# Two normalised residual layers: a routed operator mixture, then a convolution

A Trainium2 kernel in raw Bass, and a series of changes to it. Each change is traced through the code, then its result is given.

For each image, layer 0 normalises `image`, splits it into float16 HI and LO halves in `norm`, and mixes identity, 3x3 convolution, dilated convolution and average pooling by routed per-pixel weights. Layer 1 normalises the result again, convolves it and adds the residual. The sync engine loads images and copies row windows from `norm` into the two buffers `wins`. The tensor engine does the matmuls into PSUM, the scalar engine normalises and evacuates, the vector engine routes and combines, and GpSimd forms the base and pooling terms and the residual. All buffers are fixed, so counted semaphores, several of them started above zero, order their uses across and within engines.

## The inputs

The reference program's inputs, by name, type and shape:

~~~text
x: float32 [16, 32, 256, 256]
L0_conv_gw1: float32 [64, 32]
L0_conv_gb1: float32 [64]
L0_conv_gw2: float32 [4, 64]
L0_conv_gb2: float32 [4]
L0_conv_sw: float32 [4, 32]
L0_conv_sb: float32 [4]
L0_conv_k1: float32 [32, 32, 3, 3]
L0_conv_kb1: float32 [32]
L0_conv_k2: float32 [32, 32, 3, 3]
L0_conv_kb2: float32 [32]
L1_conv_weight: float32 [32, 32, 3, 3]
L1_conv_bias: float32 [32]
~~~

## The kernel

This version passes the check below.

~~~python
from contextlib import ExitStack
import numpy as np
import concourse.bass as bass
from concourse import mybir
F32 = mybir.dt.float32
F16 = mybir.dt.float16
ALU = mybir.AluOpType
ACT = mybir.ActivationFunctionType
P = 128
C = 32
B4 = P // C
N_OPS = 4
QU = 4
QT = 2
TU = QU // QT
PADW = 2
CENTRE, HALO, UPPER, LOWER = range(4)
HI, LO = 0, 1
X_SCALE = 16.0
W_SCALE = 32.0
PROB_SCALE = 1024.0
PRODUCTS = ((HI, HI), (LO, HI), (HI, LO))
GN_EPS = 1e-5
def vertical_taps():
    return [(k, b, k - b) for k in range(B4) for b in range(2) if 0 <= k - b <= 2]
def dilated_centre_taps():
    return [(k, b, (k - b) // 2 + 1) for k in range(B4) for b in range(B4) if (k - b) in (-2, 0, 2)]
def dilated_halo_taps():
    return [(k, k, 0 if k < 2 else 2) for k in range(B4)]
def build(nc, x, gw1t, gb1, gw2t, gb2, sb_, swt, k1t, kb1, k2t, kb2, l1t, l1b, avg, ident, select, vpool, out):
    NS, _, NQ, W = x.shape
    NU = NQ // QU
    NI = NU // 2
    NT = NU * TU
    HID = gw1t.shape[1]
    WP = W + 2 * PADW
    HALVES = W // P
    XCOLS = HALVES * QU * B4
    TF = QT * W
    FULL_COPIES, CONV_COPIES = 7, 4
    with ExitStack() as ctx:
        def sb(name, shape, dt=F32):
            return ctx.enter_context(nc.sbuf_tensor(name, shape, dt))
        def pb(name, shape, dt=F32):
            return ctx.enter_context(nc.psum_tensor(name, shape, dt))
        def sem(name):
            return ctx.enter_context(nc.semaphore(name))
        image = sb("image", [P, NQ, W])
        norm = sb("norm", [P, NQ + 2, 2, WP], F16)
        wins = [sb(f"wins{j}", [P, 4, QU, 2, WP], F16) for j in range(2)]
        router_w = [sb(f"router_w{n}", [P, QT, W]) for n in range(N_OPS)]
        xn = [sb(f"xn{t}", [P, QT, W]) for t in range(2)]
        vsum = sb("vsum", [P, QT, W + 2])
        pool_p = [sb(f"pool_p{t}", [P, QT, W]) for t in range(2)]
        base = [sb(f"base{t}", [P, QT, W]) for t in range(2)]
        prod = sb("prod", [P, QT, W])
        scaled = sb("scaled", [P, QT, W])
        w_v1 = sb("w_v1", [P, 3, 2, 2 * C], F16)
        w_l1 = sb("w_l1", [P, 3, 2, 2 * C], F16)
        w_dc = sb("w_dc", [P, 3, 2, P], F16)
        w_dh = sb("w_dh", [P, 3, 2, P], F16)
        w_sw = sb("w_sw", [P, 2, B4 * N_OPS], F16)
        w_pool = sb("w_pool", [P, 2 * C], F16)
        sel = sb("sel", [P, QU, N_OPS, P], F16)
        idn = sb("idn", [P, P], F16)
        avg_sb = sb("avg_sb", [P, P])
        gw1_sb = sb("gw1_sb", [P, HID])
        gb1_sb = sb("gb1_sb", [HID, 1])
        gw2_sb = sb("gw2_sb", [HID, N_OPS])
        gb2_sb = sb("gb2_sb", [P, N_OPS])
        sb_sb = sb("sb_sb", [P, N_OPS])
        biases = sb("biases", [P, 3])
        kbs = sb("kbs", [P, 2])
        bst = sb("bst", [P, NT, 6])
        mv = sb("mv", [P, 2])
        st = sb("st", [P, 16])
        D_, V2, VE, SD, R_, T1, T2, GN_, MG = (st[:, k:k + 1] for k in range(9))
        coef = [sb(f"coef{k}", [P, 4]) for k in range(2)]
        hid = sb("hid", [HID, 1])
        hid_rep = sb("hid_rep", [HID, P])
        rbias = sb("rbias", [P, N_OPS])
        logit = sb("logit", [P, N_OPS, XCOLS])
        beats1 = sb("beats1", [P, N_OPS + 1, XCOLS])
        beats2 = sb("beats2", [P, N_OPS + 2, XCOLS])
        beats3 = sb("beats3", [P, N_OPS + 3, XCOLS])
        diff1 = sb("diff1", [P, N_OPS, XCOLS])
        diff2 = sb("diff2", [P, N_OPS, XCOLS])
        top = sb("top", [P, 2, XCOLS])
        expo = sb("expo", [P, N_OPS, XCOLS])
        rden = sb("rden", [P, XCOLS])
        w_px = sb("w_px", [P, 2, QU, N_OPS, B4 * HALVES], F16)
        w_row = sb("w_row", [P, W], F16)
        p_v1 = [pb(f"p_v1_{t}", [P, QT, W]) for t in range(2)]
        p_dil = [pb(f"p_dil_{t}", [P, QT, W]) for t in range(2)]
        p_pool = pb("p_pool", [P, QT, W])
        p_w = [pb(f"p_w{j}", [P, QT, W]) for j in range(2)]
        p_misc = pb("p_misc", [P, 512])
        p_logit = p_misc[:, 0:XCOLS * N_OPS].rearrange("p (x n) -> p x n", n=N_OPS)
        p_logit_qh = p_misc[:, 0:XCOLS * N_OPS].rearrange("p (q b h n) -> p q h b n", q=QU, b=B4, n=N_OPS)
        p_stat = p_misc[:, 160:176]
        p_tr = p_misc[:, 256:256 + W // 2].bitcast(F16)
        consts_in = sem("consts_in")
        stage_zero = sem("stage_zero")
        taps_in = sem("taps_in")
        split_w = sem("split_w")
        gate_ready = sem("gate_ready")
        set_up = sem("set_up")
        init_step = sem("init_step")
        x_in = sem("x_in")
        wins_in = [sem(f"wins_in{j}") for j in range(2)]
        out_st = [sem(f"out_st{t}") for t in range(2)]
        stats_step = sem("stats_step")
        mean_in = sem("mean_in")
        stat_sum = sem("stat_sum")
        sq_in = sem("sq_in")
        sq_done = sem("sq_done")
        hid_done = sem("hid_done")
        coef_ready = sem("coef_ready")
        bst_step = sem("bst_step")
        split_step = sem("split_step")
        hi_ready = sem("hi_ready")
        lo_ready = sem("lo_ready")
        logits_ready = sem("logits_ready")
        router_step = sem("router_step")
        exp_in = sem("exp_in")
        exp_done = sem("exp_done")
        probs_ready = sem("probs_ready")
        tr_ready = sem("tr_ready")
        w_row_ready = sem("w_row_ready")
        pool_psum = sem("pool_psum")
        vsum_ready = sem("vsum_ready")
        hsum_step = sem("hsum_step")
        pw_ready = sem("pw_ready")
        router_w_ready = sem("router_w_ready")
        xn_ready = sem("xn_ready")
        w0_used = sem("w0_used")
        base_step = sem("base_step")
        base_ready = sem("base_ready")
        pool_ready = sem("pool_ready")
        v1_psum = sem("v1_psum")
        dil_psum = sem("dil_psum")
        conv_free = sem("conv_free")
        comb_step = sem("comb_step")
        comb_done = sem("comb_done")
        l1_psum = sem("l1_psum")
        l1_evac = sem("l1_evac")
        out_ready = sem("out_ready")
        flat = wins[0][:].rearrange("p a q h w -> p (a q h w)").bitcast(F32)
        widths = (3 * 2 * C, 3 * 2 * C, 3 * P, 3 * P, B4 * N_OPS)
        starts = [sum(widths[:k]) for k in range(len(widths) + 1)]
        stage_v1, stage_l1, stage_dc, stage_dh = (
            flat[:, starts[k]:starts[k + 1]].rearrange("p (a m) -> p a m", a=3) for k in range(4))
        stage_sw = flat[:, starts[4]:starts[5]]
        STAGED = [(stage_v1, [w_v1[:, :, p_, :] for p_ in (HI, LO)]), (stage_l1, [w_l1[:, :, p_, :] for p_ in (HI, LO)]),
                  (stage_dc, [w_dc[:, :, p_, :] for p_ in (HI, LO)]), (stage_dh, [w_dh[:, :, p_, :] for p_ in (HI, LO)]),
                  (stage_sw, [w_sw[:, p_, :] for p_ in (HI, LO)])]
        N_TAPS = 2 * len(vertical_taps()) + len(dilated_centre_taps()) + len(dilated_halo_taps()) + B4
        small = [(avg_sb[:], avg), (idn[:], ident), (sel[:].rearrange("p q n m -> p (q n m)"), select),
                 (w_pool[:], vpool), (gb1_sb[:], gb1), (gw2_sb[:], gw2t), (gb2_sb[:], gb2), (sb_sb[:], sb_),
                 (biases[:, 0:1], kb1), (biases[:, 1:2], kb2), (biases[:, 2:3], l1b)]
        small += [(gw1_sb[C * b:C * b + C, :], gw1t) for b in range(B4)]
        block = ctx.enter_context(nc.Block())
        def unit(n, u):
            return n * NU + u
        def tile(n, u, t):
            return n * NT + u * TU + t
        def wins_count(n, layer, i):
            per_image = NI * 16 * (FULL_COPIES + CONV_COPIES)
            return n * per_image + (layer * NI * FULL_COPIES + i * (CONV_COPIES if layer else FULL_COPIES)) * 16
        def steps(eng, body, first, last):
            if last - first == 1:
                body(first)
            elif last > first:
                with eng.Fori(first, last) as i:
                    body(i)
        def images(eng, body):
            if NS > 2:
                with eng.Fori(0, NS - 1) as n:
                    body(n, False)
            elif NS == 2:
                body(0, False)
            body(NS - 1, True)
        def held(eng, count):
            if not isinstance(count, int):
                eng.compute_val(count)
            return count
        def q_tile(u, t):
            return bass.ds(u * QU + t * QT, QT)
        class Order:
            def __init__(self, eng, s, calls, per):
                self.eng, self.s, self.start, self.per, self.k = eng, s, calls * per, per, 0
            def mark(self, ins):
                self.k += 1
                return ins.then_inc(self.s, 1)
            def wait(self):
                self.eng.wait_ge(self.s, self.start + self.k)
            def close(self):
                assert self.k == self.per, (self.k, self.per)
        @block.sync
        def _(sp):
            def load_x(n, i):
                q = bass.ds(i * 2 * QU, 2 * QU)
                sp.dma_start(image[:, q, :], x[n, :, q, :] if isinstance(n, int) else
                             x[bass.ds(n, 1), :, q, :].rearrange("a p q w -> (a p) q w")).then_inc(x_in, 16)
            for dst, src in small:
                sp.dma_start(dst, src).then_inc(consts_in, 16)
            sp.wait_ge(stage_zero, 1)
            for k, b, kh in vertical_taps():
                rows, cols = slice(C * k, C * k + C), slice(C * b, C * b + C)
                sp.dma_start(stage_v1[rows, :, cols], k1t[:, kh, :, :]).then_inc(taps_in, 16)
                sp.dma_start(stage_l1[rows, :, cols], l1t[:, kh, :, :]).then_inc(taps_in, 16)
            for stage, taps in ((stage_dc, dilated_centre_taps()), (stage_dh, dilated_halo_taps())):
                for k, b, kh in taps:
                    sp.dma_start(stage[C * k:C * k + C, :, C * b:C * b + C], k2t[:, kh, :, :]).then_inc(taps_in, 16)
            for b in range(B4):
                sp.dma_start(stage_sw[C * b:C * b + C, N_OPS * b:N_OPS * b + N_OPS], swt).then_inc(taps_in, 16)
            for i in range(NI):
                if i:
                    sp.wait_ge(x_in, 16 * i)
                load_x(0, i)
            sp.wait_ge(set_up, 1)
            def window_copies(n, layer, i, j, end):
                u = 2 * i + j
                split = held(sp, n * 2 * NT + layer * NT + (NT if end else (u + 2) * TU))
                dil_done = held(sp, 2 + (n + 1) * NT if layer else tile(n, u, 0))
                l1_done = held(sp, tile(n, u, 0) if layer else 2 + n * NT)
                sp.wait_ge(dil_psum, dil_done)
                sp.wait_ge(l1_psum, l1_done)
                sp.wait_ge(hi_ready, split)
                sp.wait_ge(lo_ready, split)
                before, here, after = (bass.ds(u * QU + d, QU) for d in range(3))
                def copy(kind, dst, src, q):
                    sp.dma_start(wins[j][dst, kind, :, :, :], norm[src, q, :, :]).then_inc(wins_in[j], 16)
                if layer == 0:
                    copy(CENTRE, slice(0, P), slice(0, P), here)
                copy(UPPER, slice(0, C), slice(3 * C, P), before)
                copy(UPPER, slice(C, P), slice(0, 3 * C), here)
                copy(LOWER, slice(0, 3 * C), slice(C, P), here)
                copy(LOWER, slice(3 * C, P), slice(0, C), after)
                if layer == 0:
                    copy(HALO, slice(0, 2 * C), slice(2 * C, P), before)
                    copy(HALO, slice(2 * C, P), slice(0, 2 * C), after)
            def image_body(n, last):
                def step0(i, end=False):
                    window_copies(n, 0, i, 0, False)
                    window_copies(n, 0, i, 1, end)
                steps(sp, step0, 0, NI - 1)
                step0(NI - 1, True)
                def step1(i, first=False, end=False):
                    window_copies(n, 1, i, 0, False)
                    window_copies(n, 1, i, 1, end)
                    if not first and not last:
                        next_x(i - 1)
                def next_x(i):
                    outputs_made = held(sp, 2 + tile(n, 2 * i + 2, 0))
                    loaded = held(sp, (n * NI + i + NI) * 16)
                    sp.wait_ge(out_ready, outputs_made)
                    sp.wait_ge(x_in, loaded)
                    load_x(n + 1, i)
                step1(0, first=True)
                steps(sp, step1, 1, NI - 1)
                step1(NI - 1, end=True)
                if not last:
                    next_x(NI - 1)
            images(sp, image_body)
        @block.vector
        def _(dve):
            for s_, k in ((conv_free, 2), (comb_done, 2)):
                dve.sem_inc(s_, k)
            nc.vector.memset(flat[:, 0:starts[-1]], 0.0).then_inc(stage_zero, 1)
            init = Order(dve, init_step, 0, 22)
            init.mark(nc.vector.memset(norm[:, 0, :, :], 0.0))
            init.mark(nc.vector.memset(norm[:, NQ + 1, :, :], 0.0))
            init.mark(nc.vector.memset(norm[:, 1:NQ + 1, :, 0:PADW], 0.0))
            init.mark(nc.vector.memset(norm[:, 1:NQ + 1, :, PADW + W:WP], 0.0))
            init.mark(nc.vector.memset(vsum[:, :, 0:1], 0.0))
            init.mark(nc.vector.memset(vsum[:, :, W + 1:W + 2], 0.0))
            init.mark(nc.vector.memset(beats1[:], 0.0))
            init.mark(nc.vector.memset(beats2[:], 0.0))
            for m, v in enumerate((2.0, 0.0, 0.0, 0.0, -1.0, 0.0, 1.0)):
                init.mark(nc.vector.memset(beats3[:, m, :], v))
            dve.wait_ge(taps_in, 16 * N_TAPS)
            dve.wait_ge(consts_in, 16 * len(small))
            for src, _ in STAGED:
                init.mark(nc.vector.tensor_scalar(src, src, W_SCALE, None, ALU.mult))
            init.wait()
            for src, dst in STAGED:
                nc.vector.tensor_copy(dst[HI], src).then_inc(split_w, 1)
            dve.wait_ge(split_w, len(STAGED))
            for src, dst in STAGED:
                nc.vector.tensor_tensor(dst[LO], src, dst[HI], ALU.subtract).then_inc(split_w, 1)
            init.mark(nc.vector.tensor_scalar(kbs[:], biases[:, 0:2], X_SCALE * W_SCALE, None, ALU.mult))
            init.mark(nc.vector.tensor_tensor(sb_sb[:], sb_sb[:], gb2_sb[:], ALU.add))
            dve.wait_ge(split_w, 2 * len(STAGED))
            init.wait()
            nc.vector.memset(rden[:], 0.0).then_inc(set_up, 1)
            init.close()
            def tile_stats(u, t):
                nc.vector.bn_stats(bst[:, bass.ds(u * TU + t, 1), :].rearrange("p a s -> p (a s)"),
                                   image[:, q_tile(u, t), :].rearrange("p q w -> p (q w)")).then_inc(bst_step, 1)
            def x_stats(n, i):
                dve.wait_ge(x_in, (n * NI + i + 1) * 16)
                for j in range(2):
                    for t in range(TU):
                        tile_stats(2 * i + j, t)
            def finish_stats(n, layer):
                s = Order(dve, stats_step, n * 2 + layer, 8)
                dve.wait_ge(bst_step, n * 2 * NT + layer * NT + NT)
                c = coef[layer]
                nc.vector.memset(T1, 0.0)
                nc.vector.bn_aggr(mv[:], bst[:].rearrange("p a s -> p (a s)")).then_inc(mean_in, 1)
                dve.wait_ge(mean_in, n * 2 + layer + 1)
                dve.wait_ge(stat_sum, n * 6 + layer * 4 + 1)
                s.mark(nc.vector.tensor_copy(MG, p_stat[:, 0:1]))
                s.wait()
                s.mark(nc.vector.tensor_tensor(D_, mv[:, 0:1], MG, ALU.subtract))
                s.wait()
                nc.vector.scalar_tensor_tensor(V2, D_, D_, mv[:, 1:2], ALU.mult, ALU.add).then_inc(sq_in, 1)
                dve.wait_ge(stat_sum, n * 6 + layer * 4 + 2)
                nc.vector.tensor_scalar(VE, p_stat[:, 1:2], GN_EPS, None, ALU.add).then_inc(sq_in, 1)
                dve.wait_ge(sq_done, n * 2 + layer + 1)
                s.mark(nc.vector.reciprocal(R_, SD))
                s.wait()
                s.mark(nc.vector.scalar_tensor_tensor(T1, R_, R_, VE, ALU.mult, ALU.mult))
                s.wait()
                s.mark(nc.vector.tensor_scalar(T2, T1, -0.5, 1.5, ALU.mult, ALU.add))
                s.wait()
                s.mark(nc.vector.tensor_tensor(c[:, 0:1], R_, T2, ALU.mult))
                s.wait()
                s.mark(nc.vector.scalar_tensor_tensor(c[:, 1:2], MG, -1.0, c[:, 0:1], ALU.mult, ALU.mult))
                s.mark(nc.vector.tensor_tensor(GN_, D_, c[:, 0:1], ALU.mult))
                s.wait()
                nc.vector.tensor_scalar(c[:, 2:4], c[:, 0:2], X_SCALE, None, ALU.mult).then_inc(coef_ready, 1)
                s.close()
            def gate(n):
                dve.wait_ge(hid_done, n + 1)
                nc.vector.tensor_copy(hid_rep[:], hid[:].to_broadcast([HID, P])).then_inc(sq_in, 1)
                dve.wait_ge(stat_sum, n * 6 + 4)
                nc.vector.tensor_tensor(rbias[:], p_stat[:, 4:8], sb_sb[:], ALU.add).then_inc(gate_ready, 1)
            def split_unit(n, layer, u):
                c = coef[layer]
                for t in range(TU):
                    k = n * 2 * NT + layer * NT + u * TU + t
                    src = image[:, q_tile(u, t), :]
                    dst = norm[:, bass.ds(u * QU + t * QT + 1, QT), :, PADW:PADW + W]
                    dve.wait_ge(lo_ready, k)
                    nc.vector.tensor_scalar(scaled[:], src, c[:, 2:3], c[:, 3:4], ALU.mult,
                                            ALU.add).then_inc(split_step, 1)
                    dve.wait_ge(split_step, k + 1)
                    dve.wait_ge(hi_ready, k + 1)
                    nc.vector.tensor_tensor(dst[:, :, LO, :], scaled[:], dst[:, :, HI, :],
                                            ALU.subtract).then_inc(lo_ready, 1)
            def router(n, u):
                k = unit(n, u)
                s = Order(dve, router_step, k, 17)
                dve.wait_ge(logits_ready, k + 1)
                bias = rbias[:].rearrange("p (n o) -> p n o", o=1).to_broadcast([P, N_OPS, XCOLS])
                s.mark(nc.vector.scalar_tensor_tensor(logit[:], p_logit.rearrange("p x n -> p n x"),
                                                      1.0 / (X_SCALE * W_SCALE), bias, ALU.mult, ALU.add))
                s.wait()
                for d, g in ((1, beats1), (2, beats2), (3, beats3)):
                    s.mark(nc.vector.tensor_tensor(g[:, d:N_OPS, :], logit[:, 0:N_OPS - d, :],
                                                   logit[:, d:N_OPS, :], ALU.is_ge))
                s.mark(nc.vector.tensor_tensor(top[:], logit[:, 0:2, :], logit[:, 2:4, :], ALU.max))
                s.wait()
                s.mark(nc.vector.tensor_tensor(diff1[:], beats1[:, 1:N_OPS + 1, :], beats1[:, 0:N_OPS, :],
                                               ALU.subtract))
                s.mark(nc.vector.tensor_tensor(diff2[:], beats2[:, 2:N_OPS + 2, :], beats2[:, 0:N_OPS, :],
                                               ALU.subtract))
                s.mark(nc.vector.tensor_tensor(top[:, 0, :], top[:, 0, :], top[:, 1, :], ALU.max))
                s.wait()
                s.mark(nc.vector.tensor_tensor(diff1[:], diff1[:], diff2[:], ALU.add))
                peak = top[:, 0:1, :].to_broadcast([P, N_OPS, XCOLS])
                nc.vector.tensor_tensor(logit[:], logit[:], peak, ALU.subtract).then_inc(exp_in, 1)
                s.wait()
                s.mark(nc.vector.tensor_tensor(diff2[:], beats3[:, 3:N_OPS + 3, :], beats3[:, 0:N_OPS, :],
                                               ALU.subtract))
                s.wait()
                s.mark(nc.vector.tensor_tensor(diff1[:], diff1[:], diff2[:], ALU.add))
                s.wait()
                dve.wait_ge(exp_done, k + 1)
                s.mark(nc.vector.scalar_tensor_tensor(expo[:], diff1[:], 0.0, expo[:], ALU.is_ge, ALU.mult))
                s.wait()
                s.mark(nc.vector.tensor_tensor(top[:], expo[:, 0:2, :], expo[:, 2:4, :], ALU.add))
                s.wait()
                s.mark(nc.vector.tensor_tensor(top[:, 0, :], top[:, 0, :], top[:, 1, :], ALU.add))
                s.wait()
                s.mark(nc.vector.reciprocal(rden[:], top[:, 0, :]))
                s.wait()
                recip = rden[:].rearrange("p (o x) -> p o x", o=1).to_broadcast([P, N_OPS, XCOLS])
                s.mark(nc.vector.scalar_tensor_tensor(logit[:], expo[:], PROB_SCALE, recip, ALU.mult, ALU.mult))
                s.wait()
                lg = logit[:].rearrange("p n (q b) -> p n q b", q=QU)
                px = w_px[:].rearrange("p a q n b -> p a n q b")
                s.mark(nc.vector.tensor_copy(px[:, HI], lg))
                s.wait()
                nc.vector.tensor_tensor(px[:, LO], lg, px[:, HI], ALU.subtract).then_inc(probs_ready, 1)
                s.close()
            def combine(n, u, t):
                k = tile(n, u, t)
                s = Order(dve, comb_step, k, 3)
                dst = image[:, q_tile(u, t), :]
                dve.wait_ge(v1_psum, k + 1)
                dve.wait_ge(router_w_ready, 2 + 4 * k + 2)
                dve.wait_ge(comb_done, 2 + k)
                s.mark(nc.vector.scalar_tensor_tensor(prod[:], p_v1[t][:], kbs[:, 0:1], router_w[1][:],
                                                      ALU.add, ALU.mult))
                dve.wait_ge(dil_psum, 2 + k + 1)
                dve.wait_ge(router_w_ready, 2 + 4 * k + 3)
                nc.vector.scalar_tensor_tensor(router_w[2][:], p_dil[t][:], kbs[:, 1:2], router_w[2][:],
                                               ALU.add, ALU.mult).then_inc(conv_free, 1)
                dve.wait_ge(conv_free, 2 + k + 1)
                s.wait()
                s.mark(nc.vector.tensor_tensor(prod[:], prod[:], router_w[2][:], ALU.add))
                dve.wait_ge(pool_ready, 1 + k + 1)
                s.wait()
                s.mark(nc.vector.tensor_tensor(prod[:], prod[:], pool_p[t][:], ALU.add))
                dve.wait_ge(base_ready, k + 1)
                s.wait()
                nc.vector.tensor_tensor(dst, prod[:], base[t][:], ALU.add).then_inc(comb_done, 1)
                dve.wait_ge(comb_done, 2 + k + 1)
                tile_stats(u, t)
                s.close()
            def image_body(n, last):
                finish_stats(n, 0)
                dve.wait_ge(coef_ready, 2 * n + 1)
                dve.wait_ge(wins_in[0], wins_count(n, 0, 0))
                dve.wait_ge(wins_in[1], wins_count(n, 0, 0))
                split_unit(n, 0, 0)
                split_unit(n, 0, 1)
                gate(n)
                dve.wait_ge(gate_ready, n + 1)
                router(n, 0)
                def step0(i, end=False):
                    for j in range(2):
                        u = 2 * i + j
                        if not end:
                            split_unit(n, 0, u + 2)
                        combine(n, u, 0)
                        if not (end and j == 1):
                            router(n, u + 1)
                        combine(n, u, 1)
                steps(dve, step0, 0, NI - 1)
                step0(NI - 1, True)
                finish_stats(n, 1)
                dve.wait_ge(coef_ready, 2 * n + 2)
                dve.wait_ge(wins_in[0], wins_count(n, 1, 0))
                dve.wait_ge(wins_in[1], wins_count(n, 1, 0))
                split_unit(n, 1, 0)
                split_unit(n, 1, 1)
                def step1(i, first=False, end=False):
                    if not end:
                        split_unit(n, 1, 2 * i + 2)
                        split_unit(n, 1, 2 * i + 3)
                    if not first and not last:
                        x_stats(n + 1, i - 1)
                step1(0, first=True)
                steps(dve, step1, 1, NI - 1)
                step1(NI - 1, end=True)
                if not last:
                    x_stats(n + 1, NI - 1)
            steps(dve, lambda i: x_stats(0, i), 0, NI)
            images(dve, image_body)
        @block.scalar
        def _(act):
            for s_ in (router_w_ready, l1_evac):
                act.sem_inc(s_, 2)
            act.wait_ge(set_up, 1)
            def stats_root(n, layer):
                act.wait_ge(sq_in, n * 5 + layer * 3 + 2)
                nc.scalar.activation(SD, VE, ACT.Sqrt).then_inc(sq_done, 1)
            def hi_unit(n, layer, u):
                c = coef[layer]
                for t in range(TU):
                    nc.scalar.activation(norm[:, bass.ds(u * QU + t * QT + 1, QT), HI, PADW:PADW + W],
                                         image[:, q_tile(u, t), :], ACT.Identity, bias=c[:, 3:4],
                                         scale=c[:, 2:3]).then_inc(hi_ready, 1)
            def exps(n, u):
                act.wait_ge(exp_in, unit(n, u) + 1)
                nc.scalar.activation(expo[:], logit[:], ACT.Exp).then_inc(exp_done, 1)
            def weights_row(n, u):
                act.wait_ge(tr_ready, unit(n, u) + 1)
                nc.scalar.copy(w_row[:], p_tr).then_inc(w_row_ready, 1)
            UNSCALE = [1.0 / PROB_SCALE, 1.0 / (PROB_SCALE * X_SCALE * W_SCALE),
                       1.0 / (PROB_SCALE * X_SCALE * W_SCALE), 1.0 / (PROB_SCALE * X_SCALE * 9.0)]
            def evacuate(n, u, t):
                k = tile(n, u, t)
                act.wait_ge(w0_used, k)
                nc.scalar.activation(xn[t][:], image[:, q_tile(u, t), :], ACT.Identity, bias=coef[0][:, 1:2],
                                     scale=coef[0][:, 0:1]).then_inc(xn_ready, 1)
                act.wait_ge(pool_psum, k + 1)
                act.wait_ge(hsum_step, 2 * k + 2)
                nc.scalar.copy(vsum[:, :, 1:1 + W], p_pool[:]).then_inc(vsum_ready, 1)
                for m in range(N_OPS):
                    act.wait_ge(pw_ready, 4 * k + m + 1)
                    if m == 0:
                        act.wait_ge(w0_used, k + 1)
                    elif m == 3:
                        act.wait_ge(pool_ready, k + 1)
                    elif m == 1:
                        act.wait_ge(conv_free, k + 2)
                    elif m == 2:
                        act.wait_ge(comb_done, k + 2)
                    nc.scalar.activation(router_w[m][:], p_w[m % 2][:], ACT.Copy,
                                         scale=UNSCALE[m]).then_inc(router_w_ready, 1)
            def conv_out(n, u, t):
                k = tile(n, u, t)
                act.wait_ge(l1_psum, 2 + k + 1)
                act.wait_ge(out_ready, k + 1)
                nc.scalar.activation(xn[t][:], p_v1[t][:], ACT.Identity, bias=biases[:, 2:3],
                                     scale=1.0 / (X_SCALE * W_SCALE)).then_inc(l1_evac, 1)
            def store(n, u, t):
                act.wait_ge(out_ready, 2 + tile(n, u, t) + 1)
                q = q_tile(u, t)
                act.dma_start(out[n, :, q, :] if isinstance(n, int) else
                              out[bass.ds(n, 1), :, q, :].rearrange("a p q w -> (a p) q w"),
                              router_w[t][:]).then_inc(out_st[t], 16)
            def image_body(n, last):
                stats_root(n, 0)
                act.wait_ge(stat_sum, n * 6 + 3)
                nc.scalar.activation(hid[:], p_stat[0:HID, 2:3], ACT.Relu, bias=gb1_sb[:],
                                     scale=1.0 / B4).then_inc(hid_done, 1)
                act.wait_ge(coef_ready, 2 * n + 1)
                act.wait_ge(wins_in[0], wins_count(n, 0, 0))
                act.wait_ge(wins_in[1], wins_count(n, 0, 0))
                act.wait_ge(out_st[0], unit(n, 0) * 16)
                act.wait_ge(out_st[1], unit(n, 0) * 16)
                hi_unit(n, 0, 0)
                hi_unit(n, 0, 1)
                exps(n, 0)
                weights_row(n, 0)
                def step0(i, end=False):
                    for j in range(2):
                        u = 2 * i + j
                        if not end:
                            hi_unit(n, 0, u + 2)
                        evacuate(n, u, 0)
                        if not (end and j == 1):
                            exps(n, u + 1)
                        evacuate(n, u, 1)
                        if not (end and j == 1):
                            weights_row(n, u + 1)
                steps(act, step0, 0, NI - 1)
                step0(NI - 1, True)
                stats_root(n, 1)
                act.wait_ge(coef_ready, 2 * n + 2)
                act.wait_ge(wins_in[0], wins_count(n, 1, 0))
                act.wait_ge(wins_in[1], wins_count(n, 1, 0))
                hi_unit(n, 1, 0)
                hi_unit(n, 1, 1)
                def step1(i, end=False):
                    for j in range(2):
                        u = 2 * i + j
                        if not end:
                            hi_unit(n, 1, u + 2)
                        conv_out(n, u, 0)
                        conv_out(n, u, 1)
                        store(n, u, 0)
                        store(n, u, 1)
                steps(act, step1, 0, NI - 1)
                step1(NI - 1, True)
            images(act, image_body)
            act.wait_ge(out_st[0], NS * NU * 16)
            act.wait_ge(out_st[1], NS * NU * 16)
        @block.gpsimd
        def _(pool):
            for s_, k in ((hsum_step, 2), (w0_used, 1), (pool_ready, 1), (out_ready, 2)):
                pool.sem_inc(s_, k)
            pool.wait_ge(set_up, 1)
            def base_and_pool(n, u, t):
                k = tile(n, u, t)
                pool.wait_ge(xn_ready, k + 1)
                pool.wait_ge(comb_done, k + 1)
                pool.wait_ge(vsum_ready, k + 1)
                nc.gpsimd.tensor_tensor(pool_p[t][:], vsum[:, :, 0:W], vsum[:, :, 1:1 + W], ALU.add).then_inc(hsum_step, 1)
                pool.wait_ge(hsum_step, 2 + 2 * k + 1)
                nc.gpsimd.tensor_tensor(pool_p[t][:], pool_p[t][:], vsum[:, :, 2:2 + W], ALU.add).then_inc(hsum_step, 1)
                pool.wait_ge(router_w_ready, 2 + 4 * k + 1)
                nc.gpsimd.tensor_tensor(base[t][:], xn[t][:], router_w[0][:], ALU.mult).then_inc(w0_used, 1)
                pool.wait_ge(w0_used, 1 + k + 1)
                nc.gpsimd.tensor_tensor(base[t][:], base[t][:], image[:, q_tile(u, t), :],
                                        ALU.add).then_inc(base_ready, 1)
                pool.wait_ge(router_w_ready, 2 + 4 * k + 4)
                pool.wait_ge(hsum_step, 2 + 2 * k + 2)
                nc.gpsimd.tensor_tensor(pool_p[t][:], pool_p[t][:], router_w[3][:], ALU.mult).then_inc(pool_ready, 1)
            def residual(n, u, t):
                k = tile(n, u, t)
                pool.wait_ge(l1_evac, 2 + k + 1)
                pool.wait_ge(out_st[t], unit(n, u) * 16)
                nc.gpsimd.tensor_tensor(router_w[t][:], xn[t][:], image[:, q_tile(u, t), :],
                                        ALU.add).then_inc(out_ready, 1)
            def image_body(n, last):
                def step0(i):
                    for j in range(2):
                        for t in range(TU):
                            base_and_pool(n, 2 * i + j, t)
                def step1(i):
                    for j in range(2):
                        for t in range(TU):
                            residual(n, 2 * i + j, t)
                steps(pool, step0, 0, NI)
                steps(pool, step1, 0, NI)
            images(pool, image_body)
        @block.tensor
        def _(pe):
            for s_ in (dil_psum, l1_psum):
                pe.sem_inc(s_, 2)
            pe.wait_ge(set_up, 1)
            mm = nc.tensor.matmul
            def moving(j, kind, t, part_, kw, dil):
                off = PADW + (kw - 1) * dil
                return wins[j][:, kind, t * QT:(t + 1) * QT, part_, off:off + W]
            def group_stats(n, layer):
                pe.wait_ge(mean_in, 2 * n + layer + 1)
                mm(p_stat[:, 0:1], avg_sb[:], mv[:, 0:1], start=True, stop=True).then_inc(stat_sum, 1)
                pe.wait_ge(sq_in, n * 5 + layer * 3 + 1)
                mm(p_stat[:, 1:2], avg_sb[:], V2, start=True, stop=True).then_inc(stat_sum, 1)
            def gate(n):
                pe.wait_ge(coef_ready, 2 * n + 1)
                mm(p_stat[0:HID, 2:3], gw1_sb[:], GN_, start=True, stop=True).then_inc(stat_sum, 1)
                pe.wait_ge(sq_in, n * 5 + 3)
                mm(p_stat[:, 4:8], hid_rep[:], gw2_sb[:], start=True, stop=True).then_inc(stat_sum, 1)
            def logits(n, u, j):
                for q in range(QU):
                    for h in range(HALVES):
                        for m, (xp, wp) in enumerate(PRODUCTS):
                            px = wins[j][:, CENTRE, q, xp, PADW + h * P:PADW + h * P + P]
                            last = mm(p_logit_qh[:, q, h], px, w_sw[:, wp, :],
                                      start=m == 0, stop=m == len(PRODUCTS) - 1)
                last.then_inc(logits_ready, 1)
            def transpose_weights(n, u):
                pe.wait_ge(probs_ready, unit(n, u) + 1)
                for h in range(HALVES):
                    src = w_px[:].rearrange("p a q n (b h) -> p h (a q n b)", h=HALVES)[:, h]
                    last = nc.tensor.transpose(p_tr[:, h * P:(h + 1) * P], src, idn[:])
                last.then_inc(tr_ready, 1)
            def vertical(dst, weights, j, t, parts):
                todo = [(kw, xp, wp) for kw in range(3) for xp, wp in parts]
                for m, (kw, xp, wp) in enumerate(todo):
                    for half, kind in enumerate((UPPER, LOWER)):
                        last = mm(dst[half * 2 * C:(half + 1) * 2 * C, :, :], weights[:, kw, wp, :],
                                  moving(j, kind, t, xp, kw, 1), start=m == 0, stop=m == len(todo) - 1)
                return last
            def op_weight(n, u, t, m):
                k = tile(n, u, t)
                pe.wait_ge(router_w_ready, 4 * k + m + 1)
                for g in range(QT):
                    last = mm(p_w[m % 2][:, g, :], sel[:, t * QT + g, m, :], w_row[:], start=True, stop=True)
                last.then_inc(pw_ready, 1)
            def layer0_tile(n, u, j, t):
                k = tile(n, u, t)
                pe.wait_ge(vsum_ready, k)
                for m, xp in enumerate((HI, LO)):
                    for half, kind in enumerate((UPPER, LOWER)):
                        last = mm(p_pool[half * 2 * C:(half + 1) * 2 * C, :, :], w_pool[:],
                                  moving(j, kind, t, xp, 1, 1), start=m == 0, stop=m == 1)
                last.then_inc(pool_psum, 1)
                pe.wait_ge(conv_free, k + 1)
                vertical(p_v1[t], w_v1, j, t, PRODUCTS).then_inc(v1_psum, 1)
                pe.wait_ge(w_row_ready, unit(n, u) + 1)
                op_weight(n, u, t, 0)
                op_weight(n, u, t, 1)
                todo = [(w, kind, kw, xp, wp) for w, kind in ((w_dc, CENTRE), (w_dh, HALO))
                        for kw in range(3) for xp, wp in PRODUCTS]
                for m, (w, kind, kw, xp, wp) in enumerate(todo):
                    if m == len(todo) // 2:
                        op_weight(n, u, t, 2)
                        op_weight(n, u, t, 3)
                    last = mm(p_dil[t][:], w[:, kw, wp, :], moving(j, kind, t, xp, kw, 2),
                              start=m == 0, stop=m == len(todo) - 1)
                last.then_inc(dil_psum, 1)
                return last
            def windows_in(n, layer, i, j):
                pe.wait_ge(wins_in[j], wins_count(n, layer, i + 1))
            def image_body(n, last_image):
                group_stats(n, 0)
                gate(n)
                windows_in(n, 0, 0, 0)
                pe.wait_ge(gate_ready, n + 1)
                logits(n, 0, 0)
                transpose_weights(n, 0)
                def step0(i, end=False):
                    for j in range(2):
                        u = 2 * i + j
                        layer0_tile(n, u, j, 0)
                        if not (end and j == 1):
                            windows_in(n, 0, i + j, 1 - j)
                            logits(n, u + 1, 1 - j)
                        layer0_tile(n, u, j, 1)
                        if not (end and j == 1):
                            transpose_weights(n, u + 1)
                steps(pe, step0, 0, NI - 1)
                step0(NI - 1, True)
                group_stats(n, 1)
                def step1(i):
                    for j in range(2):
                        u = 2 * i + j
                        windows_in(n, 1, i, j)
                        for t in range(TU):
                            k = tile(n, u, t)
                            pe.wait_ge(l1_evac, k + 1)
                            vertical(p_v1[t], w_l1, j, t, PRODUCTS).then_inc(l1_psum, 1)
                steps(pe, step1, 0, NI)
            images(pe, image_body)
def layout(inputs):
    x = np.asarray(inputs["x"])
    n, c, h, w = x.shape
    q = h // B4
    g = {k: np.asarray(v) for k, v in inputs.items()}
    taps = lambda a: np.ascontiguousarray(a.transpose(1, 2, 3, 0))
    per_partition = lambda a: np.ascontiguousarray(np.tile(a, B4)[:, None])
    everywhere = lambda a: np.ascontiguousarray(np.tile(a[None, :], (P, 1)))
    avg = np.zeros((P, P), np.float32)
    group = (np.arange(P) % C) // 2
    avg[group[:, None] == group[None, :]] = 1.0 / (2 * B4)
    ident = np.eye(P, dtype=np.float16)
    select = np.zeros((P, QU, N_OPS, P), np.float16)
    for part_ in range(2):
        for qq in range(QU):
            for op in range(N_OPS):
                for b in range(B4):
                    select[((part_ * QU + qq) * N_OPS + op) * B4 + b, qq, op, C * b:C * b + C] = 1
    vpool = np.zeros((P, 2 * C), np.float16)
    for k, b, _ in vertical_taps():
        vpool[C * k + np.arange(C), C * b + np.arange(C)] = 1
    return {
        "x": np.ascontiguousarray(x.reshape(n, c, q, B4, w).transpose(0, 3, 1, 2, 4)).reshape(n, P, q, w),
        "gw1t": np.ascontiguousarray(g["L0_conv_gw1"].T), "gb1": np.ascontiguousarray(g["L0_conv_gb1"][:, None]),
        "gw2t": np.ascontiguousarray(g["L0_conv_gw2"].T), "gb2": everywhere(g["L0_conv_gb2"]),
        "sb_": everywhere(g["L0_conv_sb"]), "swt": np.ascontiguousarray(g["L0_conv_sw"].T),
        "k1t": taps(g["L0_conv_k1"]), "kb1": per_partition(g["L0_conv_kb1"]),
        "k2t": taps(g["L0_conv_k2"]), "kb2": per_partition(g["L0_conv_kb2"]),
        "l1t": taps(g["L1_conv_weight"]), "l1b": per_partition(g["L1_conv_bias"]),
        "avg": avg, "ident": ident, "select": select.reshape(P, -1), "vpool": vpool,
    }
def kernel(**inputs):
    import concourse.bacc as _bacc
    from concourse.bass_utils import run_bass_kernel_spmd as _run
    nc = _bacc.Bacc("TRN2", target_bir_lowering=False, num_devices=1)
    arrays = layout(inputs)
    args = {k: nc.dram_tensor(f"in_{k}", a.shape, mybir.dt.from_np(a.dtype), kind="ExternalInput").ap()
            for k, a in arrays.items()}
    n, p, q, w = arrays["x"].shape
    out = nc.dram_tensor("out_y", (n, p, q, w), F32, kind="ExternalOutput").ap()
    build(nc, out=out, **args)
    r = _run(nc, [{f"in_{k}": a for k, a in arrays.items()}], core_ids=[0])
    y = r.results[0]["out_y"]
    return y.reshape(n, B4, C, q, w).transpose(0, 2, 3, 1, 4).reshape(n, C, q * B4, w)
~~~

## The check

Each version is built for the chip and then run in the instruction-level simulator with its race detector on. The run must end, and the outputs must be finite and agree with the reference within bounds. A version can fail by a data race (a PSUM bank conflict among them), a semaphore race, a deadlock, NaN or inf, wrong values, a read of memory that it has not written, or a refusal by the build. The simulator fills memory that was never written with NaN and refuses most reads of bytes that still belong to an earlier tile.

## Change 1, to the kernel above

~~~diff
--- before.py
+++ after.py
@@ -221,13 +221,11 @@
             sp.wait_ge(set_up, 1)
             def window_copies(n, layer, i, j, end):
                 u = 2 * i + j
-                split = held(sp, n * 2 * NT + layer * NT + (NT if end else (u + 2) * TU))
-                dil_done = held(sp, 2 + (n + 1) * NT if layer else tile(n, u, 0))
-                l1_done = held(sp, tile(n, u, 0) if layer else 2 + n * NT)
-                sp.wait_ge(dil_psum, dil_done)
-                sp.wait_ge(l1_psum, l1_done)
+                split = n * 2 * NT + layer * NT + (NT if end else (u + 2) * TU)
                 sp.wait_ge(hi_ready, split)
                 sp.wait_ge(lo_ready, split)
+                sp.wait_ge(dil_psum, 2 + (n + 1) * NT if layer else tile(n, u, 0))
+                sp.wait_ge(l1_psum, tile(n, u, 0) if layer else 2 + n * NT)
                 before, here, after = (bass.ds(u * QU + d, QU) for d in range(3))
                 def copy(kind, dst, src, q):
                     sp.dma_start(wins[j][dst, kind, :, :, :], norm[src, q, :, :]).then_inc(wins_in[j], 16)
~~~

The change drops the `held` calls in `window_copies`, gives the count expressions straight to `wait_ge`, and puts the waits on `hi_ready` and `lo_ready` before those on `dil_psum` and `l1_psum`. Two things are to be checked: whether all four waits still precede every copy into `wins[j]`, and whether each count, computed inside `wait_ge` from loop variables, has the value meant for that iteration.

In the new order `sp.wait_ge(hi_ready, split)`, `sp.wait_ge(lo_ready, split)` and the waits on `dil_psum` and `l1_psum` all stand above `def copy`. SP issues nothing between them, and these semaphores only rise, so a count once reached stays reached. The DMA page of the Trainium skill says that a semaphore wait happens on the issuing sequencer before dispatch. Every copy into `wins[j]` follows all four waits, whichever is met first.

`held` returned `count` unchanged, so the same expressions reach `wait_ge`. Other engines already pass loop expressions straight to it, as `dve.wait_ge(lo_ready, k)` does in `split_unit`. `(u + 2) * TU` tiles cover units through `u + 1`, whose first row is the furthest that `after` reads. `dil_psum` and `l1_psum` start at 2, so `tile(n, u, 0)` stands for two tiles fewer: units through `u - 2`, the previous user of `wins[j]`. `2 + (n + 1) * NT` is the whole of layer 0 through image `n`, and `2 + n * NT` the whole of layer 1 of earlier images. Each count keeps its meaning in every iteration.

Verdict: it passes the check.

Result: the version passed the check.

## Change 2, to the kernel above

~~~diff
--- before.py
+++ after.py
@@ -372,7 +372,6 @@
                 s.mark(nc.vector.tensor_tensor(diff1[:], diff1[:], diff2[:], ALU.add))
                 peak = top[:, 0:1, :].to_broadcast([P, N_OPS, XCOLS])
                 nc.vector.tensor_tensor(logit[:], logit[:], peak, ALU.subtract).then_inc(exp_in, 1)
-                s.wait()
                 s.mark(nc.vector.tensor_tensor(diff2[:], beats3[:, 3:N_OPS + 3, :], beats3[:, 0:N_OPS, :],
                                                ALU.subtract))
                 s.wait()
~~~

The change removes the `s.wait()` in `router` between the subtraction that increments `exp_in` and the instruction that rewrites `diff2` from `beats3`. Two things are to be checked: whether the add that reads `diff2` into `diff1` is ordered before the new write of `diff2`, and whether the next `s.wait()` covers both operands of the following add into `diff1`.

In `router` each `s.mark` adds one to `router_step`, and `s.wait()` asks for the marks made so far. The add of `diff2` into `diff1` is mark 9, and the last `s.wait()` before it asks for 8. The subtraction into `logit` then increments only `exp_in`, and nobody on the vector engine waits there. Next comes mark 10, which writes all of `diff2` from `beats3`. With the wait for 9 gone, no line between mark 9 and mark 10 asks for more than 8, so the write of `diff2` has no semaphore order after the add that reads it.

The `s.wait()` after mark 10 asks for 10. That count needs both mark 9, which made `diff1`, and mark 10, which made `diff2`, so the following add into `diff1` has both operands.

On a chip the strict-FIFO vector queue runs the whole `logit` subtraction between the two, so the add has consumed `diff2` by then; what is broken is the check's rule. The rewrite of `diff2` races with the read in mark 9.

Verdict: it fails with a data race.

Result: the version failed with a data race.

~~~text
RaceCondition: Single-core race (core 0)
WRITE(diff2) without proper synchronization with prior op READ(diff2) which is DVE instruction #98, but this WRITE is only synchronized with DVE instructions through #97.
Prior Instruction I-1060 : DVE TensorTensor wait:S[router_step]>=R[DVE_tmp_1057] out=[dt.float32@diff1_set:[[128, 128], [1, 128]]] in=[dt.float32@diff1_set:[[128, 128], [1, 128]], dt.float32@diff2_set:[[128, 128], [1, 128]]] op=AluOpType.add  update:S[router_step]++1
Current Instruction I-1062 : DVE TensorTensor out=[dt.float32@diff2_set:[[128, 128], [1, 128]]] in=[dt.float32@beats3_set+96:[[224, 128], [1, 128]], dt.float32@beats3_set:[[224, 128], [1, 128]]] op=AluOpType.subtract  update:S[router_step]++1
~~~

## Change 3, on top of change 1

~~~diff
--- before.py
+++ after.py
@@ -180,10 +180,6 @@
             elif NS == 2:
                 body(0, False)
             body(NS - 1, True)
-        def held(eng, count):
-            if not isinstance(count, int):
-                eng.compute_val(count)
-            return count
         def q_tile(u, t):
             return bass.ds(u * QU + t * QT, QT)
         class Order:
@@ -250,10 +246,8 @@
                     if not first and not last:
                         next_x(i - 1)
                 def next_x(i):
-                    outputs_made = held(sp, 2 + tile(n, 2 * i + 2, 0))
-                    loaded = held(sp, (n * NI + i + NI) * 16)
-                    sp.wait_ge(out_ready, outputs_made)
-                    sp.wait_ge(x_in, loaded)
+                    sp.wait_ge(out_ready, 2 + tile(n, 2 * i + 2, 0))
+                    sp.wait_ge(x_in, (n * NI + i + NI) * 16)
                     load_x(n + 1, i)
                 step1(0, first=True)
                 steps(sp, step1, 1, NI - 1)
@@ -305,7 +299,6 @@
                 s = Order(dve, stats_step, n * 2 + layer, 8)
                 dve.wait_ge(bst_step, n * 2 * NT + layer * NT + NT)
                 c = coef[layer]
-                nc.vector.memset(T1, 0.0)
                 nc.vector.bn_aggr(mv[:], bst[:].rearrange("p a s -> p (a s)")).then_inc(mean_in, 1)
                 dve.wait_ge(mean_in, n * 2 + layer + 1)
                 dve.wait_ge(stat_sum, n * 6 + layer * 4 + 1)
@@ -655,7 +648,6 @@
                 last.then_inc(pool_psum, 1)
                 pe.wait_ge(conv_free, k + 1)
                 vertical(p_v1[t], w_v1, j, t, PRODUCTS).then_inc(v1_psum, 1)
-                pe.wait_ge(w_row_ready, unit(n, u) + 1)
                 op_weight(n, u, t, 0)
                 op_weight(n, u, t, 1)
                 todo = [(w, kind, kw, xp, wp) for w, kind in ((w_dc, CENTRE), (w_dh, HALO))
@@ -677,6 +669,7 @@
                 pe.wait_ge(gate_ready, n + 1)
                 logits(n, 0, 0)
                 transpose_weights(n, 0)
+                pe.wait_ge(w_row_ready, unit(n, 0) + 1)
                 def step0(i, end=False):
                     for j in range(2):
                         u = 2 * i + j
@@ -687,6 +680,7 @@
                         layer0_tile(n, u, j, 1)
                         if not (end and j == 1):
                             transpose_weights(n, u + 1)
+                            pe.wait_ge(w_row_ready, unit(n, u + 1) + 1)
                 steps(pe, step0, 0, NI - 1)
                 step0(NI - 1, True)
                 group_stats(n, 1)
~~~

The change deletes `held`, inlines the counts in `next_x`, removes the memset of `T1`, and moves the `w_row_ready` wait from `layer0_tile` to after each `transpose_weights`. Two things are to be checked: whether `weights_row` can finish without anything the tensor engine issues after the moved wait, and whether `T1` is written before each read in `finish_stats`.

The first moved wait follows `transpose_weights(n, 0)`. `weights_row(n, 0)` needs `tr_ready`, from those transposes, and what precedes it on the scalar engine: `hi_unit` and `exps(n, 0)`, fed by the issued statistics, gate and `logits(n, 0, 0)`. For unit `u + 1`, `weights_row` stands after `evacuate(n, u, 1)`. With `k` that tile, this needs `pool_psum` at `k + 1` and `pw_ready` up to `4 * k + 4`, both issued in `layer0_tile(n, u, j, 1)` before the wait. Its `conv_free` and `comb_done` counts of `k + 2`, less the start of 2, ask for tiles through `k - 1`; `pool_ready` and `w0_used` at `k + 1`, less 1, ask for the same. Nothing issued after the wait is needed, so no circle forms. Both tiles of a unit still come after the wait for that unit's row.

`T1` is one column of `st`. In `finish_stats` its value comes from `scalar_tensor_tensor(T1, R_, R_, VE, ...)`, a marked write followed by `s.wait()`, and only then does the `tensor_scalar` into `T2` read it. No other line reads `T1`, so the memset supplied nothing. The deleted `held` has no caller left.

Verdict: it passes the check.

Result: the version passed the check.

## Change 4, to the kernel above

~~~diff
--- before.py
+++ after.py
@@ -252,10 +252,8 @@
                     if not first and not last:
                         next_x(i - 1)
                 def next_x(i):
-                    outputs_made = held(sp, 2 + tile(n, 2 * i + 2, 0))
-                    loaded = held(sp, (n * NI + i + NI) * 16)
-                    sp.wait_ge(out_ready, outputs_made)
-                    sp.wait_ge(x_in, loaded)
+                    sp.wait_ge(out_ready, 2 + tile(n, 2 * i + 2, 0))
+                    sp.wait_ge(x_in, (n * NI + i + NI) * 16)
                     load_x(n + 1, i)
                 step1(0, first=True)
                 steps(sp, step1, 1, NI - 1)
@@ -307,7 +305,6 @@
                 s = Order(dve, stats_step, n * 2 + layer, 8)
                 dve.wait_ge(bst_step, n * 2 * NT + layer * NT + NT)
                 c = coef[layer]
-                nc.vector.memset(T1, 0.0)
                 nc.vector.bn_aggr(mv[:], bst[:].rearrange("p a s -> p (a s)")).then_inc(mean_in, 1)
                 dve.wait_ge(mean_in, n * 2 + layer + 1)
                 dve.wait_ge(stat_sum, n * 6 + layer * 4 + 1)
@@ -657,7 +654,6 @@
                 last.then_inc(pool_psum, 1)
                 pe.wait_ge(conv_free, k + 1)
                 vertical(p_v1[t], w_v1, j, t, PRODUCTS).then_inc(v1_psum, 1)
-                pe.wait_ge(w_row_ready, unit(n, u) + 1)
                 op_weight(n, u, t, 0)
                 op_weight(n, u, t, 1)
                 todo = [(w, kind, kw, xp, wp) for w, kind in ((w_dc, CENTRE), (w_dh, HALO))
@@ -679,6 +675,7 @@
                 pe.wait_ge(gate_ready, n + 1)
                 logits(n, 0, 0)
                 transpose_weights(n, 0)
+                pe.wait_ge(w_row_ready, unit(n, 0) + 1)
                 def step0(i, end=False):
                     for j in range(2):
                         u = 2 * i + j
@@ -689,6 +686,7 @@
                         layer0_tile(n, u, j, 1)
                         if not (end and j == 1):
                             transpose_weights(n, u + 1)
+                            pe.wait_ge(w_row_ready, unit(n, u + 1) + 1)
                 steps(pe, step0, 0, NI - 1)
                 step0(NI - 1, True)
                 group_stats(n, 1)
~~~

The change passes the counts in `next_x` directly to `wait_ge`, removes the memset of `T1`, and moves the `w_row_ready` wait from `layer0_tile` to after each `transpose_weights`. Two things are to be checked: whether every `op_weight` follows a wait that covers its unit's write of `w_row`, and whether the waits in `next_x` still hold `load_x` until the `image` rows it overwrites are free.

`weights_row` increments `w_row_ready` once per unit, `NU` times per image. The tensor engine now waits for `unit(n, 0) + 1` before `step0`, and for `unit(n, u + 1) + 1` after each `transpose_weights(n, u + 1)`. Both tiles of a unit, with their four `op_weight` calls each, come after its wait, and the last unit was awaited one pass earlier. `weights_row(n, u + 1)` follows `evacuate(n, u, 1)`, which needs from the tensor engine only matmuls issued before the wait, so it finishes. Every `op_weight` reads a row that is written.

`out_ready` starts at 2, so `2 + tile(n, 2 * i + 2, 0)` stands for the residuals of units through `2 * i + 1`, among them the two units whose rows `load_x(n + 1, i)` overwrites. A residual waits for `l1_evac`, which follows `l1_psum`, whose windows waited for `hi_ready` and `lo_ready`; the normalising reads of those rows are therefore over too. `x_in` at `(n * NI + i + NI) * 16` is every earlier load. `held` returned these same expressions, and both waits precede `load_x`, so the rows are free. `T1` is read only into `T2`, after a marked write and an `s.wait()`, so its memset supplied nothing.

Verdict: it passes the check.

Result: the version passed the check.

## Change 5, on top of change 4

~~~diff
--- before.py
+++ after.py
@@ -305,6 +305,7 @@
                 s = Order(dve, stats_step, n * 2 + layer, 8)
                 dve.wait_ge(bst_step, n * 2 * NT + layer * NT + NT)
                 c = coef[layer]
+                nc.vector.memset(T1, 0.0)
                 nc.vector.bn_aggr(mv[:], bst[:].rearrange("p a s -> p (a s)")).then_inc(mean_in, 1)
                 dve.wait_ge(mean_in, n * 2 + layer + 1)
                 dve.wait_ge(stat_sum, n * 6 + layer * 4 + 1)
@@ -654,6 +655,7 @@
                 last.then_inc(pool_psum, 1)
                 pe.wait_ge(conv_free, k + 1)
                 vertical(p_v1[t], w_v1, j, t, PRODUCTS).then_inc(v1_psum, 1)
+                pe.wait_ge(w_row_ready, unit(n, u) + 1)
                 op_weight(n, u, t, 0)
                 op_weight(n, u, t, 1)
                 todo = [(w, kind, kw, xp, wp) for w, kind in ((w_dc, CENTRE), (w_dh, HALO))
@@ -675,7 +677,6 @@
                 pe.wait_ge(gate_ready, n + 1)
                 logits(n, 0, 0)
                 transpose_weights(n, 0)
-                pe.wait_ge(w_row_ready, unit(n, 0) + 1)
                 def step0(i, end=False):
                     for j in range(2):
                         u = 2 * i + j
@@ -686,7 +687,6 @@
                         layer0_tile(n, u, j, 1)
                         if not (end and j == 1):
                             transpose_weights(n, u + 1)
-                            pe.wait_ge(w_row_ready, unit(n, u + 1) + 1)
                 steps(pe, step0, 0, NI - 1)
                 step0(NI - 1, True)
                 group_stats(n, 1)
~~~

The change restores the memset of `T1` in `finish_stats` and puts the `w_row_ready` wait back in `layer0_tile`, in place of the waits after `transpose_weights`. Two things are to be checked: whether the memset of `T1` is ordered against the other accesses of `T1`, and whether the wait in `layer0_tile` covers each unit's write of `w_row` before `op_weight` reads it.

`nc.vector.memset(T1, 0.0)` stands before `bn_aggr`, on the vector engine that makes every access of `T1`. The earlier read, into `T2` in the previous `finish_stats`, is marked and followed by `s.wait()`, so it is done before the memset. After the memset, `bn_aggr` increments `mean_in`, and the engine waits for it; the PSUM page of the Trainium skill calls this engine's queue strict FIFO, so the memset lies behind that count. Waits on `stat_sum` and `sq_done` follow before `scalar_tensor_tensor(T1, ...)` writes `T1` again. The memset is ordered on both sides.

`layer0_tile` waits for `w_row_ready` at `unit(n, u) + 1` ahead of `op_weight(n, u, t, 0)`, in both tiles. `weights_row` increments once per unit, so that count includes this unit's write, and the calls for 1, 2 and 3 come later in the same function. The write needs `tr_ready`, from transposes issued before the tile, and follows `evacuate` of the unit before, whose matmuls were issued earlier too. The wait therefore ends, and each read of `w_row` follows its write.

Verdict: it passes the check.

Result: the version passed the check.

## Change 6, on top of change 3

~~~diff
--- before.py
+++ after.py
@@ -669,7 +669,6 @@
                 pe.wait_ge(gate_ready, n + 1)
                 logits(n, 0, 0)
                 transpose_weights(n, 0)
-                pe.wait_ge(w_row_ready, unit(n, 0) + 1)
                 def step0(i, end=False):
                     for j in range(2):
                         u = 2 * i + j
~~~

The change removes the tensor engine's wait on `w_row_ready` after the first `transpose_weights` of each image and keeps the one inside `step0`. Two things are to be checked: whether `weights_row` has read `p_tr` before `logits` for the next unit writes `p_misc`, and whether `op_weight` in each image's first unit reads `w_row` only after that unit's `weights_row` has written it.

For units after the first, the wait kept in `step0` precedes `layer0_tile` and so the next `logits`. For the first unit, `logits(n, 1, 1)` comes after `layer0_tile(n, 0, 0, 0)`. There, with `k = n * NT`, `op_weight` for `m = 2` waits for `router_w_ready` at `4 * k + 3`. The start of 2 leaves `4 * k + 1` evacuations, the last being this tile's `m == 0`. On the strict-FIFO scalar queue that evacuation stands behind `weights_row(n, 0)`, so `p_tr` is read before `p_misc` is written again.

`op_weight` for `m = 0` comes sooner in that tile and waits only for `4 * k + 1`. In the first image this is 1, and the semaphore starts at 2. The waits above it, `vsum_ready` at `k` and `conv_free` at `k + 1`, concern earlier tiles. `probs_ready`, awaited in `transpose_weights`, covers the exponentials but not `weights_row`, which itself waits for `tr_ready`.

No wait therefore stands between `nc.scalar.copy(w_row[:], p_tr)` and the first matmul that streams `w_row`, and the tensor engine may read the row before it is written.

Verdict: it fails with a data race.

Result: the version failed with a data race.

~~~text
RaceCondition: Single-core race (core 0)
READ(w_row) without proper synchronization with prior op WRITE(w_row) which is Activation instruction #8, but this READ is only synchronized with Activation instructions through #7.
Prior Instruction I-3082 : ACT TensorCopy wait:S[tr_ready]>=R[Activation_tmp_3077] out=[dt.float16@w_row_set:[[256, 128], [1, 256]]] in=[dt.float16@p_misc_set+512:[[1024, 128], [1, 256]]]  update:S[w_row_ready]++1
Current Instruction I-4911 :  PE Matmult wait:S[router_w_ready]>=R[PE_tmp_4908] out=[dt.float32@p_w0_set:[[512, 128], [1, 256]]] in=[dt.float16@w_row_set:[[256, 128], [1, 256]], dt.float16@sel_set:[[2048, 128], [1, 128]]] start_tensor_calc=True stop_tensor_calc=True tile_size=(128, 128) tile_position=(0, 0) 
~~~
